# A change to a kernel

A Trainium2 kernel in Tile. Each change is traced through the code before it is run; then its result is given, and at the end why.

## The inputs

The reference program's inputs, by name, type and shape:

~~~text
x: float32 [2708, 512]
adj: float32 [2708, 2708]
L0_gnn_W: float32 [512, 512]
L0_gnn_b: float32 [512]
L2_gnn_W_sa: float32 [512, 512]
L2_gnn_a_sa: float32 [1, 1024]
L2_gnn_W_gcnb: float32 [512, 512]
L2_gnn_b_gcnb: float32 [512]
L2_gnn_Wa: float32 [1, 1024]
L2_gnn_ba: float32 [1]
L2_gnn_Wb: float32 [1, 1024]
L2_gnn_bb: float32 [1]
L3_gnn_weight: float32 [512, 512]
~~~

## The kernel

This version passes the check below. Parts that the changes do not touch are left out, as marked.

~~~python
from contextlib import ExitStack, contextmanager
import concourse.bass as bass
import concourse.tile as tile
from concourse import mybir
from concourse.masks import make_identity
from concourse._compat import with_exitstack
F32 = mybir.dt.float32
F32R = mybir.dt.float32r
BF16 = mybir.dt.bfloat16
F16 = mybir.dt.float16
I32 = mybir.dt.int32
AF = mybir.ActivationFunctionType
ALU = mybir.AluOpType
AX = mybir.AxisListType
PSUM = bass.MemoryType.PSUM
DRAM = bass.MemoryType.DRAM
P = 128
LN_EPS = 1e-5
HEAD_EPS = 1e-12
SUM_EPS = 1e-5
SLOPE = 0.01
MASKED = 1e30
WHOLE128 = 1.5 * 2.0**30
ROOM = (0, 9, 8, 7, 7, 6, 6, 6, 5, 5, 5, 5, 5, 4, 4, 4, 4, 4, 4, 4, 4, 1)
DIRECT = {1: (0, 1), 2: (0,), 3: (0,), 5: (0,), 8: (0,), 9: (0,),
          13: (0,), 14: (0,), 15: (0,), 16: (0,), 17: (0,)}
GROUPS = (
    (1,), (2, 3), (4, 5, 6), (7, 8, 9), (10, 11, 12), (13, 14, 15), (16, 17, 18), (19, 20), (21,),
)
WHOLE3 = 5
AHEAD3 = 5
FETCHES3 = 3
def over_partitions(row: bass.AP, n: int):
    return bass.AP(tensor=row.tensor, offset=row.offset, ap=[[0, P], [1, n]])
@with_exitstack
def dense_layers(
    ctx: ExitStack,
    tc: tile.TileContext,
    x: bass.AP,
    adj: bass.AP,
    adj_t: bass.AP,
    w0_t: bass.AP,
    b0: bass.AP,
    w_sa: bass.AP,
    a_sa: bass.AP,
    w_gcnb: bass.AP,
    b_gcnb: bass.AP,
    wa: bass.AP,
    ba: bass.AP,
    wb: bass.AP,
    bb: bass.AP,
    w3_t: bass.AP,
    out: bass.AP,
):
    nc = tc.nc
    N, D = x.shape
    KC = D // P
    NB = -(-N // P)
    W = 2 * P
    NG = -(-N // W)
    CH = 3
    NFULL = N // P
    AHEAD = 6
    PREP = 2
    def rows(b: int) -> int:
        return min(P, N - b * P)
    def width(g: int) -> int:
        return min(W, N - g * W)
    def blocks(g: int):
        return [b for b in (2 * g, 2 * g + 1) if b < NB]
    parts = [(j, min(CH, NFULL - j), P) for j in range(0, NFULL, CH)]
    if N % P:
        parts.append((NFULL, 1, N % P))
    NPART = len(parts)
    PER_LAYER = NG * NPART
    const = ctx.enter_context(tc.tile_pool(name="const", bufs=1))
    feat = ctx.enter_context(tc.tile_pool(name="feat", bufs=1))
    fa_ctx = ctx.enter_context(ExitStack())
    stream = ctx.enter_context(tc.tile_pool(name="stream", bufs=AHEAD + 1))
    work = ctx.enter_context(tc.tile_pool(name="work", bufs=2))
    small = ctx.enter_context(tc.tile_pool(name="small", bufs=4))
    ps_mm = ctx.enter_context(tc.tile_pool(name="ps_mm", bufs=6, space=PSUM))
    ps_sm = ctx.enter_context(tc.tile_pool(name="ps_sm", bufs=2, space=PSUM))
    fb = [feat.tile([P, D], F32, tag=f"fb{b}", name=f"fb{b}") for b in range(NB)]
    fc = [feat.tile([P, D], F32, tag=f"fc{b}", name=f"fc{b}") for b in range(NB)]
    fa_pool = fa_ctx.enter_context(tc.tile_pool(name="feat_a", bufs=1))
    fa = [fa_pool.tile([P, D], F32, tag=f"fa{b}", name=f"fa{b}") for b in range(NB)]
    ident = const.tile([P, P], F32, name="ident")
    make_identity(nc, ident)
    ident_b = const.tile([P, P], BF16, name="ident_b")
    nc.vector.tensor_copy(ident_b, ident)
    ones = const.tile([P, 1], F32, name="ones")
    nc.vector.memset(ones, 1.0)
    half = const.tile([P, NB], F32, name="half")
    nc.vector.memset(half, 0.5)
    neg_half = const.tile([P, 1], F32, name="neg_half")
    nc.vector.memset(neg_half, -0.5)
    b0_row = const.tile([P, D], F32, name="b0_row")
    nc.scalar.dma_start(b0_row, over_partitions(b0, D))
    bg_row = const.tile([P, D], F32, name="bg_row")
    nc.scalar.dma_start(bg_row, over_partitions(b_gcnb, D))
    ba_col = const.tile([P, 1], F32, name="ba_col")
    nc.scalar.dma_start(ba_col, over_partitions(ba, 1))
    bb_col = const.tile([P, 1], F32, name="bb_col")
    nc.scalar.dma_start(bb_col, over_partitions(bb, 1))
    row_sum = const.tile([P, NB], F32, name="row_sum")
    row_cnt = const.tile([P, NB], F32, name="row_cnt")
    dinv = const.tile([P, NB], F32, name="dinv")
    head = const.tile([P, NB], F32, name="head")
    rdeg = const.tile([P, NB], F32, name="rdeg")
    nc.vector.memset(row_sum, 1.0)
    nc.vector.memset(row_cnt, 1.0)
    cols = const.tile([P, NB, 6], F32, name="cols")
    nc.vector.memset(cols, 1.0)
    chunk_of = {}
    issued = [0]
    def load_until(k: int):
        while issued[0] <= min(k, 4 * PER_LAYER - 1):
            i = issued[0]
            g, part = divmod(i % PER_LAYER, NPART)
            j0, nj, r = parts[part]
            w = width(g)
            t = stream.tile([P, CH, W], F32, tag="adj", name=f"adj{i}")
            nc.sync.dma_start(
                t[:r, :nj, :w],
                adj_t[j0 * P : j0 * P + (nj - 1) * P + r, g * W : g * W + w].rearrange(
                    "(j p) i -> p j i", p=r
                ),
            )
            chunk_of[i] = t
            issued[0] += 1
    def run_layer(layer: int, products, prep, finish):
        base = layer * PER_LAYER
        ready = {}
        acc = {}
        for k in range(PER_LAYER):
            for q in range(k, min(k + PREP, PER_LAYER - 1) + 1):
                if q not in ready:
                    load_until(base + q + (AHEAD - PREP))
                    ready[q] = prep(*divmod(q, NPART), chunk_of.pop(base + q))
            g, part = divmod(k, NPART)
            operands = ready.pop(k)
            if part == 0:
                acc = {
                    b: [ps_mm.tile([P, D], F32, tag="mm", name=f"l{layer}_{n}_{b}") for n in products]
                    for b in blocks(g)
                }
            j0, nj, r = parts[part]
            for jj in range(nj):
                j = j0 + jj
                for ib, b in enumerate(blocks(g)):
                    m = rows(b)
                    for ps, terms in zip(acc[b], operands):
                        for n, (lhs, rhs) in enumerate(terms):
                            nc.tensor.matmul(
                                ps[:m, :],
                                lhs[:r, jj, ib * P : ib * P + m],
                                rhs[j][:r, :],
                                start=(j == 0 and n == 0),
                                stop=(j == NB - 1 and n == len(terms) - 1),
                            )
            if part == NPART - 1:
                for b in blocks(g):
                    finish(b, *acc[b])
    def transposed(pool, src, b: int, dt, eye, name: str):
        m = rows(b)
        ps = ps_sm.tile([P, KC, P], dt, tag="sm", name=f"{name}p{b}")
        for k in range(KC):
            nc.tensor.transpose(ps[:, k, :m], src[:m, k * P : (k + 1) * P], eye[:m, :m])
        t = pool.tile([P, KC, P], dt, tag=name, name=f"{name}{b}", bufs=2)
        nc.scalar.copy(t[:, :, :m], ps[:, :, :m])
        return t
    def project(xt, b: int, weight, name: str):
        m = rows(b)
        ps = ps_mm.tile([P, D], F32, tag="mm", name=f"{name}{b}")
        for k in range(KC):
            nc.tensor.matmul(
                ps[:m, :], xt[:, k, :m], weight[:, k, :], start=(k == 0), stop=(k == KC - 1)
            )
        return ps
    def as_row(dst, src, name: str):
        for b0_ in range(0, NB, KC):
            ps = ps_sm.tile([P, KC * P], F32, tag="sm", name=f"{name}{b0_}")
            n = 0
            for b in range(b0_, min(b0_ + KC, NB)):
                m = rows(b)
                nc.tensor.transpose(
                    ps[:, n : n + m], src(b)[:m].to_broadcast([m, P]), ident[:m, :m]
                )
                n += m
            nc.scalar.copy(dst[:, b0_ * P : b0_ * P + n], ps[:, :n])
    def layernorm(dst, t, m: int, name: str):
        st = small.tile([P, 6], F32, tag="st", name=f"st_{name}")
        nc.vector.bn_stats(st[:m], t[:m])
        mv = small.tile([P, 2], F32, tag="mv", name=f"mv_{name}")
        nc.vector.bn_aggr(mv[:m], st[:m])
        rs = small.tile([P, 1], F32, tag="rs", name=f"rs_{name}")
        nc.vector.tensor_scalar(rs[:m], mv[:m, 1:2], LN_EPS, None, op0=ALU.add)
        nc.gpsimd.tensor_tensor(rs[:m], rs[:m], neg_half[:m], op=ALU.pow)
        nc.vector.tensor_scalar(
            dst[:m], t[:m], mv[:m, 0:1], rs[:m], op0=ALU.subtract, op1=ALU.mult
        )
    def weights(dst, src):
        nc.scalar.dma_start(dst, src.rearrange("(k p) o -> p k o", p=P))
    with tc.tile_pool(name="pre0", bufs=1) as pre:
        w0 = pre.tile([P, KC, D], F32, name="w0")
        weights(w0, w0_t)
        for b in range(NB):
            m = rows(b)
            nc.scalar.dma_start(fb[b][:m], x[b * P : b * P + m, :])
            ar = pre.tile([P, N], F32, tag="arow", name=f"arow{b}", bufs=2)
            nc.sync.dma_start(ar[:m], adj[b * P : b * P + m, :])
            xt = transposed(pre, fb[b], b, F32, ident, "xt0_")
            ps = project(xt, b, w0, "y0_")
            nc.scalar.activation(ar[:m], ar[:m], AF.Copy, accum_out=row_sum[:m, b : b + 1])
            nc.vector.tensor_scalar(
                ar[:m], ar[:m], 0.0, 0.0, op0=ALU.is_gt, op1=ALU.add,
                accum_out=row_cnt[:m, b : b + 1],
            )
            dc = dinv[:m, b : b + 1]
            nc.vector.tensor_scalar(dc, row_sum[:m, b : b + 1], 1.0, None, op0=ALU.add)
            nc.gpsimd.tensor_tensor(dc, dc, neg_half[:m], op=ALU.pow)
            nc.vector.tensor_scalar(fc[b][:m], ps[:m], dc, None, op0=ALU.mult)
            nc.vector.tensor_tensor(fb[b][:m], fb[b][:m], b0_row[:m], op=ALU.add)
        nc.gpsimd.tensor_tensor(head, row_cnt, half, op=ALU.pow)
        nc.vector.tensor_scalar(head, head, HEAD_EPS, None, op0=ALU.max)
        nc.vector.reciprocal(head, head)
        nc.vector.tensor_tensor(rdeg, row_cnt, head, op=ALU.mult)
        nc.vector.tensor_tensor(rdeg, rdeg, row_sum, op=ALU.add)
        nc.vector.reciprocal(rdeg, rdeg)
    def finish0(b, ps):
        m = rows(b)
        t = work.tile([P, D], F32, tag="t", name=f"t0_{b}")
        nc.vector.tensor_tensor(t[:m], ps[:m], fc[b][:m], op=ALU.add)
        nc.vector.scalar_tensor_tensor(
            t[:m], t[:m], dinv[:m, b : b + 1], fb[b][:m], op0=ALU.mult, op1=ALU.add
        )
        layernorm(fa[b], t, m, f"0_{b}")
    run_layer(0, ["y"], lambda g, part, a: [[(a, fc)]], finish0)
    with tc.tile_pool(name="l1", bufs=1) as l1:
        head_row = l1.tile([P, N], F32, name="head_row")
        as_row(head_row, lambda b: head[:, b : b + 1], "head_")
        def prep1(g, part, a):
            j0, nj, r = parts[part]
            w = width(g)
            inc = l1.tile([P, CH, W], F32, tag="inc", name=f"inc{g}_{part}", bufs=PREP + 2)
            row = head_row[:r, None, g * W : g * W + w].to_broadcast([r, nj, w])
            av = a[:r, :nj, :w]
            nc.vector.scalar_tensor_tensor(
                inc[:r, :nj, :w], av, 0.0, row, op0=ALU.is_gt, op1=ALU.mult
            )
            nc.vector.tensor_tensor(inc[:r, :nj, :w], inc[:r, :nj, :w], av, op=ALU.add)
            return [[(inc, fa)]]
        def finish1(b, ps):
            m = rows(b)
            t = work.tile([P, D], F32, tag="t", name=f"t1_{b}")
            nc.vector.scalar_tensor_tensor(
                t[:m], ps[:m], rdeg[:m, b : b + 1], fa[b][:m], op0=ALU.mult, op1=ALU.add
            )
            layernorm(fb[b], t, m, f"1_{b}")
        run_layer(1, ["e"], prep1, finish1)
    with tc.tile_pool(name="l2", bufs=1) as l2:
        sl_row = l2.tile([P, N], F32, name="sl_row")
        with tc.tile_pool(name="pre2", bufs=1) as pre:
            wsa = pre.tile([P, KC, D], F32, name="wsa")
            weights(wsa, w_sa)
            wg = pre.tile([P, KC, D], F32, name="wg")
            weights(wg, w_gcnb)
            a_rows = pre.tile([P, 2 * D], F32, name="a_rows")
            nc.scalar.dma_start(a_rows, over_partitions(a_sa, 2 * D))
            vrows = pre.tile([4 * KC, P], F32, name="vrows")
            nc.scalar.dma_start(vrows[: 2 * KC], wa.rearrange("o (c q) -> (o c) q", q=P))
            nc.scalar.dma_start(vrows[2 * KC :], wb.rearrange("o (c q) -> (o c) q", q=P))
            vec = pre.tile([P, 6, KC], F32, name="vec")
            pv = ps_sm.tile([P, KC * P], F32, tag="sm", name="pv")
            nc.tensor.transpose(pv[:, : 4 * KC], vrows, ident[: 4 * KC, : 4 * KC])
            nc.vector.tensor_copy(vec[:, 0:4, :].rearrange("p t k -> p (t k)"), pv[:, : 4 * KC])
            for s in range(2):
                for k in range(KC):
                    scr = work.tile([P, D], F32, tag="t", name=f"scr{s}_{k}")
# ... lines 281 to 284 left out
            for b in range(NB):
# ... lines 286 to 289 left out
                pc = ps_sm.tile([P, KC * P], F32, tag="sm", name=f"pc{b}")
# ... lines 291 to 300 left out
        with tc.tile_pool(name="main2", bufs=2) as main:
            sums = {}
            def prep2(g, part, a):
# ... lines 304 to 306 left out
                if part == 0:
                    sums[g] = [
                        main.tile([P, W], F32, tag=f"sum_{n}", name=f"sum_{n}{g}") for n in "eab"
                    ]
                se, sa, sb = sums[g]
                z = main.tile([P, CH, W], F32, tag="z", name=f"z{g}_{part}", bufs=2)
# ... lines 313 to 319 left out
                e = main.tile([P, CH, W], F32, tag="e", name=f"e{g}_{part}", bufs=PREP + 2)
# ... lines 321 to 339 left out
            def finish2(b, p_b, p_a):
                m = rows(b)
                g, ib = divmod(b, 2)
                pc = ps_sm.tile([P, KC * P], F32, tag="sm", name=f"ps2_{b}")
# ... lines 344 to 347 left out
                att = small.tile([P, 4], F32, tag="att", name=f"att{b}")
# ... lines 349 to 355 left out
                t = work.tile([P, D], F32, tag="t", name=f"t2_{b}")
# ... lines 357 to 368 left out
    l3 = ctx.enter_context(tc.tile_pool(name="l3", bufs=1))
    xw = [l3.tile([P, D], F32R, tag=f"xw{b}", name=f"xw{b}") for b in range(NB)]
    with tc.tile_pool(name="pre3", bufs=1) as pre:
        bw = pre.tile([P, KC, D], BF16, name="bw")
        for k in range(KC):
            w3 = pre.tile([P, D], F32, tag="w3", name=f"w3_{k}")
            nc.scalar.dma_start(w3, w3_t[k * P : (k + 1) * P, :])
            neg = pre.tile([P, D], F32, tag="neg", name=f"neg{k}")
# ... lines 377 to 380 left out
        for b in range(NB):
            m = rows(b)
            bx = pre.tile([P, D], BF16, tag="bx", name=f"bx{b}", bufs=2)
# ... lines 384 to 387 left out
    def prep3(g, part, a):
        j0, nj, r = parts[part]
        w = width(g)
        av = a[:r, :nj, :w]
        hi = l3.tile([P, CH, W], F32R, tag="hi", name=f"hi{g}_{part}", bufs=PREP + 2)
        lo = l3.tile([P, CH, W], F32R, tag="lo", name=f"lo{g}_{part}", bufs=PREP + 2)
        nc.scalar.copy(hi[:r, :nj, :w], av)
        nc.vector.tensor_tensor(
            lo[:r, :nj, :w], av, hi[:r, :nj, :w].bitcast(F32), op=ALU.subtract
        )
        return [[(lo, xw), (hi, xw)]]
    def finish3(b, ps):
        m = rows(b)
        t = work.tile([P, D], F32, tag="t", name=f"t3_{b}")
        nc.vector.scalar_tensor_tensor(
            t[:m], ps[:m], 0.0, fb[b][:m], op0=ALU.max, op1=ALU.add
        )
        o = work.tile([P, D], F32, tag="o", name=f"o{b}")
        layernorm(o, t, m, f"3_{b}")
        nc.scalar.dma_start(out[b * P : b * P + m, :], o[:m])
    run_layer(3, ["o"], prep3, finish3)
@with_exitstack
def sparse_layers(ctx, tc, x, adj, adj_t, w0_t, b0, w_sa, a_sa, w_gcnb, b_gcnb, wa, ba, wb, bb, w3_t,
                  out, over):
    nc = tc.nc
    N, D = x.shape
    KC = D // P
    NB = -(-N // P)
    PAD = N
    FW = D + 4
    def rows(b: int) -> int:
        return min(P, N - b * P)
    def direct(b: int):
        return tuple(range(NB)) if b == 0 else DIRECT.get(b, ())
    def tiles(b: int) -> int:
        return len(direct(b)) + ROOM[b]
    const = ctx.enter_context(tc.tile_pool(name="s_const", bufs=1))
    feat = ctx.enter_context(tc.tile_pool(name="s_feat", bufs=1))
    small = ctx.enter_context(tc.tile_pool(name="s_small", bufs=4))
    dram = ctx.enter_context(tc.tile_pool(name="s_dram", bufs=1, space=DRAM))
    f = [feat.tile([P, FW], F32, tag=f"f{b}", name=f"f{b}") for b in range(NB)]
    f0_other = feat.tile([P, FW], F32, tag="f0_other", name="f0_other")
    first = [f[0], f0_other]
    packed = [feat.tile([P, NB, P], F32, tag="a0", name="a0")] + [
        feat.tile([P, tiles(b), rows(b)], F32, tag=f"a{b}", name=f"a{b}") for b in range(1, NB)
    ]
    index_of = {
        g[0]: const.tile([P, sum(ROOM[b] for b in g)], I32, tag=f"i{g[0]}", name=f"i{g[0]}")
# ... lines 436 to 441 left out
    y_rows = dram.tile([PAD + P, D], F32, tag="y_rows", name="y_rows")
    x1_rows = dram.tile([PAD + P, D], F32, tag="x1_rows", name="x1_rows")
    x2_rows = dram.tile([PAD + P, FW], F32, tag="x2_rows", name="x2_rows")
    xw_rows = dram.tile([PAD + P, D], F16, tag="xw_rows", name="xw_rows")
    ident = const.tile([P, P], F32, name="s_ident")
    make_identity(nc, ident)
    ones = const.tile([P, 1], F32, name="s_ones")
    nc.vector.memset(ones, 1.0)
    ones_b = const.tile([P, 1], BF16, name="s_ones_b")
    nc.vector.memset(ones_b, 1.0)
    neg_half = const.tile([P, 1], F32, name="s_neg_half")
    nc.vector.memset(neg_half, -0.5)
    row_sum = const.tile([P, NB], F32, name="s_row_sum")
    nc.vector.memset(row_sum, 1.0)
    dinv = const.tile([P, NB], F32, name="s_dinv")
    rdeg = const.tile([P, NB], F32, name="s_rdeg")
    found = const.tile([P, NB], F32, name="s_found")
    nc.vector.memset(found, 0.0)
    dia = const.tile([P, NB], F32, name="s_dia")
    dia_own = const.tile([P, NB], F32, name="s_dia_own")
    nc.vector.memset(dia_own, 0.0)
    dia_pos = const.tile([P, NB], F32, name="s_dia_pos")
    own0 = const.tile([P, NB], F32, name="s_own0")
    own1 = const.tile([P, NB], F32, name="s_own1")
    head0_row = const.tile([P, P], F32, name="s_head0_row")
    vl_row = const.tile([P, D], F32, name="s_vl_row")
    for t in (*f, f0_other):
        nc.vector.memset(t[:, D + 1 :], 0.0)
    def own_by_itself(b: int) -> bool:
        return b not in direct(b)
    def gathered(pool, dst_w: int, src, b: int, i: int, dtype=F32):
        t = pool.tile([P, FW if dst_w > D else D], dtype, tag="xg", name=f"xg{b}_{i}")
        nc.gpsimd.indirect_dma_start(
            out=t[:, :dst_w], out_offset=None, in_=src[:, :],
            in_offset=bass.IndirectOffsetOnAxis(ap=index[b][:, i : i + 1], axis=0),
        )
        return t
    @contextmanager
    def in_order():
# ... lines 481 to 485 left out
        for i in traced[start:]:
            if i.engine in ahead:
                tc.add_manual_dep(
# ... lines 489 to 495 left out
    def rsqrt_of(dst, v, m: int, n: int, name: str):
        r = small.tile([P, 2, 4], F32, tag="rsqs", name=f"rsqs_{name}")
        r0, r1 = r[:m, 0, :n], r[:m, 1, :n]
        nc.scalar.activation(r0, v, AF.Sqrt)
        newton(dst, v, r0, r1, n)
    def newton(dst, v, r0, r1, n: int):
        nc.vector.reciprocal(r0, r0)
        if n == 1:
            nc.vector.scalar_tensor_tensor(r1, r0, v, r0, op0=ALU.mult, op1=ALU.mult)
        else:
            nc.vector.tensor_tensor(r1, r0, v, op=ALU.mult)
            nc.vector.tensor_tensor(r1, r1, r0, op=ALU.mult)
        nc.vector.tensor_scalar(r1, r1, -0.5, 1.5, op0=ALU.mult, op1=ALU.add)
        nc.vector.tensor_tensor(dst, r0, r1, op=ALU.mult)
    def layernorm(dst, t, m: int, name: str, on_pool: bool = False, on_act: bool = False):
        st = small.tile([P, 6], F32, tag="st", name=f"st_{name}")
        nc.vector.bn_stats(st[:m], t[:m])
        mv = small.tile([P, 2], F32, tag="mv", name=f"mv_{name}")
        nc.vector.bn_aggr(mv[:m], st[:m])
        rs = small.tile([P, 2], F32, tag="rs", name=f"rs_{name}")
# ... lines 516 to 531 left out
    ps_mm = l01_ps.enter_context(tc.tile_pool(name="s_ps_mm", bufs=2, reuse_waits="tile", space=PSUM))
    l0_ps = ctx.enter_context(ExitStack())
    ps_t = l0_ps.enter_context(
        tc.tile_pool(name="s_ps_t", bufs=1, side="right", reuse_waits="tile", space=PSUM)
    )
    ps_s = l0_ps.enter_context(
        tc.tile_pool(name="s_ps_s", bufs=1, side="right", reuse_waits="tile", space=PSUM)
    )
    l01 = ctx.enter_context(ExitStack())
    heads = l01.enter_context(tc.tile_pool(name="s_heads", bufs=1, reuse_waits="tile"))
    head_row = heads.tile([P, N], F32, name="s_head_row")
    with tc.tile_pool(name="s_pre", bufs=1) as pre:
        TM = max(ROOM)
        TS = max(sum(ROOM[b] for b in g) for g in GROUPS)
        GM = max(len(g) for g in GROUPS)
        NT = NB + 3
        CUT = (NB // 2) * P
        arows = {}
        row_sums = pre.tile([P, NB, 2], F32, name="s_row_sums")
        def place_of_x(b: int):
            return f[b] if b else first[1]
        def load(b: int):
            m = rows(b)
            arows[b] = []
            for c0, c1 in ((0, CUT), (CUT, N)):
                ar = pre.tile([P, CUT], F32, tag="arow", name=f"arow{b}_{c0}", bufs=4)
                nc.sync.dma_start(ar[:m, : c1 - c0], adj[b * P : b * P + m, c0:c1])
                arows[b].append(ar[:m, : c1 - c0])
        def load_x(b: int):
            m = rows(b)
            nc.sync.dma_start(place_of_x(b)[:m, :D], x[b * P : b * P + m, :])
            nc.sync.dma_start(packed[0][:m, b, :], adj_t[b * P : b * P + m, 0:P])
# ... lines 564 to 567 left out
        w0 = pre.tile([P, KC, D], F32, name="s_w0")
        nc.scalar.dma_start(w0, w0_t.rearrange("(k p) o -> p k o", p=P))
        zero = pre.tile([P, D], F32, tag="y", name="s_zero", bufs=3)[:, :P]
# ... lines 571 to 577 left out
        masked = pre.tile([P, FW - D], F32, name="s_masked")
# ... lines 579 to 582 left out
        tri = pre.tile([P, P], F32, name="s_tri")
# ... lines 584 to 588 left out
        step = pre.tile([P, P], BF16, name="s_step")
# ... lines 590 to 593 left out
        off_dia = pre.tile([P, P], BF16, name="s_off_dia")
        nc.vector.tensor_scalar(off_dia, ident, 0.0, None, op0=ALU.is_equal)
        slot = pre.tile([P, TM * P], mybir.dt.int16, name="s_slot")
        nc.gpsimd.iota(slot, pattern=[[1, TM * P]], base=0, channel_multiplier=0)
        turn_i = pre.tile([P, TM], I32, name="s_turn_i")
        nc.gpsimd.iota(turn_i, pattern=[[P, TM]], base=1, channel_multiplier=1)
        order = pre.tile([P, TM], F32, name="s_order")
        nc.vector.tensor_copy(order, turn_i)
        start_i = pre.tile([P, NB], I32, name="s_start_i")
        nc.gpsimd.iota(start_i, pattern=[[P, NB]], base=-PAD, channel_multiplier=0)
        start = pre.tile([P, NB], F32, name="s_start")
        nc.vector.tensor_copy(start, start_i)
        lane_i = pre.tile([P, GM], I32, name="s_lane_i")
        nc.gpsimd.iota(lane_i, pattern=[[0, GM]], base=0, channel_multiplier=1)
        lane = pre.tile([P, GM], BF16, name="s_lane")
        nc.vector.tensor_copy(lane, lane_i)
        keep = pre.tile([P, GM, NB], BF16, name="s_keep")
        nc.vector.memset(keep, 1.0)
        nc.vector.memset(keep[:, :, 0:1], 0.0)
        def sum_rows(b: int):
            m = rows(b)
            for h, ar in enumerate(arows[b]):
                unused = pre.tile([P, CUT], mybir.dt.uint8, tag="unused", name=f"unused{b}_{h}", bufs=1)
                nc.scalar.activation(
                    unused[:m, : ar.shape[1]], ar, AF.Copy, accum_out=row_sums[:m, b, h : h + 1]
                )
        def degree(b: int):
            m = rows(b)
            deg = small.tile([P, 1], F32, tag="deg", name=f"deg{b}")
            nc.vector.scalar_tensor_tensor(
                deg[:m], row_sums[:m, b, 0:1], 1.0, row_sums[:m, b, 1:2], op0=ALU.add, op1=ALU.add
            )
            degree_of[b] = deg
        degree_of = {}
        def root(b: int):
            m = rows(b)
            deg = degree_of[b]
            root_ = small.tile([P, 2], F32, tag="root", name=f"root{b}")
            nc.scalar.activation(root_[:m, 0:1], deg[:m], AF.Sqrt)
            degree_of[b] = (deg, root_)
        def inverse_root(b: int):
            m = rows(b)
            deg, root_ = degree_of.pop(b)
            newton(dinv[:m, b : b + 1], deg[:m], root_[:m, 0:1], root_[:m, 1:2], 1)
        search = {}
        group_of = {b: g for g in GROUPS for b in g}
        def mark(b: int):
# ... lines 641 to 643 left out
            if i == 0:
                find = ps_s.tile([P, D], F32, tag="find", name=f"find{b}", bufs=2)
# ... lines 646 to 651 left out
            mask = pre.tile([P, NB * P], BF16, tag="mask", name=f"mask{b}", bufs=2)
            nc.vector.memset(mask[:, N:], 0.0)
            for ar, c0 in zip(arows[b], (0, CUT)):
# ... lines 655 to 658 left out
                if own_by_itself(b) and 0 <= own < ar.shape[1]:
# ... lines 660 to 663 left out
                    scr = small.tile([P, P], F32, tag="dia", name=f"dia{b}", bufs=1)
# ... lines 665 to 675 left out
        def own_diagonal(b: int):
            if own_by_itself(b):
                g, m = group_of[b], rows(b)
                nc.vector.scalar_tensor_tensor(
                    dia_own[:m, b : b + 1], search[g]["hits"][:m, g.index(b), b : b + 1], 0.0,
                    dia[:m, b : b + 1], op0=ALU.is_equal, op1=ALU.mult,
                )
        def count(g):
            b0_, G = g[0], len(g)
            hit = small.tile([P, GM, NB], BF16, tag="hit", name=f"hit{b0_}")
            nc.vector.tensor_scalar(hit[:, :G], search[g]["hits"], 0.0, None, op0=ALU.is_gt)
            turn = small.tile([P, GM, NB], F32, tag="turn", name=f"turn{b0_}")
# ... lines 688 to 693 left out
            table = small.tile([P, GM, NT], BF16, tag="table", name=f"table{b0_}")
# ... lines 695 to 697 left out
        def count_partitions(g):
            b0_, G = g[0], len(g)
            nc.tensor.matmul(
                search[g]["before"], tri, found[:, b0_ : b0_ + G], start=True, stop=True
            )
        def steps_of(g):
            b0_, G = g[0], len(g)
            table, diff = search[g]["table"], search[g]["diff"]
            base = small.tile([P, 2, GM], F32, tag="base", name=f"base{b0_}")
            nc.vector.tensor_copy(base[:, 0, :G], search[g]["before"])
# ... lines 708 to 718 left out
        def look_up(g):
            b0_, G = g[0], len(g)
            base, diff = search[g]["base"], search[g]["diff"]
            steps = small.tile([P, GM, NT], BF16, tag="steps", name=f"steps{b0_}")
            nc.scalar.copy(steps[:, :G], diff.rearrange("p (g c) -> p g c", g=G))
            looked = ps_s.tile([P, D], F32, tag="looked", name=f"looked{b0_}", bufs=1)
            T = sum(ROOM[b] for b in g)
            lv = looked[:, : T * NT].rearrange("p (t c) -> p t c", t=T)
            after = pre.tile([P, TS * P], BF16, tag="after", name=f"after{b0_}", bufs=1)
# ... lines 728 to 740 left out
        def keep_looked(g):
            T = sum(ROOM[b] for b in g)
            look = pre.tile([P, TS, NT], F32, tag="look", name=f"look{g[0]}", bufs=2)
            nc.scalar.copy(look[:, :T], search[g]["looked"])
            search[g]["look"] = look
        def list_nodes(g):
            b0_ = g[0]
            T = sum(ROOM[b] for b in g)
            look = search.pop(g)["look"]
            own = small.tile([P, TS], F32, tag="turns", name=f"turns{b0_}")
# ... lines 751 to 770 left out
            row_at = small.tile([P, TS], I32, tag="row_at", name=f"row_at{b0_}")
# ... lines 772 to 785 left out
        def fetch(n: int):
            for b, t, row in to_fetch[:n]:
                nc.gpsimd.indirect_dma_start(
                    out=packed[b][:, t + len(direct(b)), :], out_offset=None, in_=adj_t,
                    in_offset=bass.IndirectOffsetOnAxis(ap=row, axis=0), element_offset=b * P,
                )
            del to_fetch[:n]
        sum0 = ps_mm.tile([P, D], F32, tag="sum0", name="l0_0", bufs=1)
        summed = []
        x_t, y_of = {}, {}
        def transpose_x(b: int):
            m = rows(b)
            xr = place_of_x(b)
            pt = ps_t.tile([P, KC, P], F32, tag="t", name=f"pt0_{b}")
            for k in range(KC):
                nc.tensor.transpose(pt[:, k, :m], xr[:m, k * P : (k + 1) * P], ident[:m, :m])
            x_t[b] = pt
        def keep_transposed(b: int):
            m = rows(b)
            pt = x_t[b]
            xt = pre.tile([P, KC, P], F32, tag="xt", name=f"xt0_{b}", bufs=2)
            nc.scalar.copy(xt[:, :, :m], pt[:, :, :m])
            x_t[b] = xt
        def project0(b: int):
            m = rows(b)
            xt = x_t.pop(b)
            ps = ps_mm.tile([P, D], F32, tag="mm", name=f"y{b}")
            for k in range(KC):
                nc.tensor.matmul(
                    ps[:m], xt[:, k, :m], w0[:, k, :], start=(k == 0), stop=(k == KC - 1)
                )
            y_of[b] = ps
        def scale0(b: int):
            m = rows(b)
            ps = y_of[b]
            y = f[0] if b == 0 else pre.tile([P, D], F32, tag="y", name=f"yt{b}", bufs=3)
            nc.scalar.activation(y[:m, :D], ps[:m], AF.Copy, scale=dinv[:m, b : b + 1])
            nc.scalar.dma_start(y_rows[b * P : b * P + m, :], y[:m, :D])
            y_of[b] = y
        def fold(b: int):
            m = rows(b)
            y, xr = y_of[b], place_of_x(b)
            nc.vector.scalar_tensor_tensor(
                own0[:m, b : b + 1], dia_own[:m, b : b + 1], 1.0, dinv[:m, b : b + 1],
                op0=ALU.add, op1=ALU.mult,
            )
            nc.vector.tensor_tensor(xr[:m, :D], xr[:m, :D], b0_row[:m], op=ALU.add)
            nc.vector.scalar_tensor_tensor(
                xr[:m, :D], y[:m, :D], own0[:m, b : b + 1], xr[:m, :D], op0=ALU.mult, op1=ALU.add
            )
        def grow0(b: int):
            y, m = y_of.pop(b), rows(b)
            nc.tensor.matmul(
                sum0, packed[0][:m, b, :], y[:m, :D], start=(not summed),
                stop=(len(summed) == NB - 1),
            )
            summed.append(b)
        def add_row_sums(g):
            b0_, n, m = g[0], len(g), rows(g[0])
            nc.vector.tensor_tensor(
                row_sum[:m, b0_ : b0_ + n], row_sums[:m, b0_ : b0_ + n, 0],
                row_sums[:m, b0_ : b0_ + n, 1], op=ALU.add,
            )
        counts_of = {}
        def count_positive(g, pool):
            b0_, G, m = g[0], len(g), rows(g[0])
            hr = ps_s.tile([P, D], F32, tag="find", name=f"hr{b0_}", bufs=2)
# ... lines 853 to 858 left out
            for k, b in enumerate(g):
                n, nd = tiles(b), len(direct(b))
                valid = small.tile([P, TM], BF16, tag="valid", name=f"valid{b}")
                nc.vector.tensor_scalar(valid[:, : ROOM[b]], index[b], PAD, None, op0=ALU.is_lt)
                pos = pool.tile([P, max(ROOM) + 2, P], BF16, tag="pos", name=f"pos{b}", bufs=1)
# ... lines 864 to 870 left out
        def head_steps(g):
            b0_, G, m = g[0], len(g), rows(g[0])
            at = slice(b0_, b0_ + G)
            hd = small.tile([P, 3, GM], F32, tag="hd", name=f"hd{b0_}")
            h0, h1, cv = (hd[:m, c, :G] for c in range(3))
            r = small.tile([P, 2, GM], F32, tag="root", name=f"root_h{b0_}")
            r0, r1 = r[:m, 0, :G], r[:m, 1, :G]
            def counts():
                add_row_sums(g)
                if g == (0,):
                    nc.vector.tensor_tensor(cv, counts0[:, 0:1], counts0[:, 1:2], op=ALU.add)
                else:
                    nc.vector.tensor_tensor(
                        cv, counts_of[g][:m, D - GM : D - GM + G], dia_pos[:m, at], op=ALU.add
                    )
                nc.vector.tensor_scalar(h1, cv, HEAD_EPS**2, None, op0=ALU.max)
            def roots():
                nc.scalar.activation(r0, h1, AF.Sqrt)
            def shares():
                newton(h0, h1, r0, r1, G)
                nc.vector.tensor_tensor(h1, cv, h0, op=ALU.mult)
                nc.vector.tensor_tensor(h1, h1, row_sum[:m, at], op=ALU.add)
                nc.vector.reciprocal(rdeg[:m, at], h1)
                if g == (0,):
                    counts_of[g] = ps_s.tile([P, D], F32, tag="find", name="hr0", bufs=2)
                    return
                nc.vector.tensor_tensor(own1[:m, at], h0, dia_pos[:m, at], op=ALU.mult)
                nc.vector.tensor_tensor(own1[:m, at], own1[:m, at], dia_own[:m, at], op=ALU.add)
                nc.vector.tensor_tensor(own1[:m, at], own1[:m, at], rdeg[:m, at], op=ALU.mult)
                nc.vector.tensor_scalar(own1[:m, at], own1[:m, at], 1.0, None, op0=ALU.add)
            def spread():
                hr = counts_of[g]
                for k in range(G):
                    nc.tensor.transpose(
                        hr[:, k * m : (k + 1) * m], hd[:m, 0, k : k + 1].to_broadcast([m, P]),
                        ident[:m, :m],
                    )
            def keep_heads():
                hr = counts_of.pop(g)
                dst = head0_row if g == (0,) else head_row[:, b0_ * P : b0_ * P + G * m]
                nc.scalar.copy(dst, hr[:, : G * m])
            return [counts, roots, shares, spread, keep_heads]
        counts0 = small.tile([P, 2], F32, tag="counts", name="counts0", bufs=1)
        def count_block0():
            for h, ar in enumerate(arows.pop(0)):
                nc.vector.tensor_scalar(
                    ar, ar, 0.0, 0.0, op0=ALU.is_gt, op1=ALU.add, accum_out=counts0[:, h : h + 1]
                )
        last_at = {g: arrival.index(g[-1]) for g in GROUPS}
        NTURN = len(arrival)
        def came(at: int):
            return arrival[at] if 0 <= at < NTURN else None
        def each(action, at: int):
            if 0 <= at < NTURN:
                action(arrival[at])
        def turn(at: int):
            step_of = {at - last_at[g]: g for g in GROUPS}
            def chain(action, since: int):
                if since in step_of:
                    action(step_of[since])
# ... lines 931 to 957 left out
        room = pre.tile([1, NB], F32, name="s_room")
        for b in range(NB):
            nc.vector.memset(room[:, b : b + 1], float(P * ROOM[b]))
        tot = ps_s.tile([P, D], F32, tag="find", name="tot", bufs=2)
        nc.tensor.matmul(tot[0:1, :NB], ones, found, start=True, stop=True)
        n_over = pre.tile([1, 1], F32, name="s_n_over")
# ... lines 964 to 966 left out
    work = ctx.enter_context(tc.tile_pool(name="s_work", bufs=2, side="right", reuse_waits="tile"))
    w2 = ctx.enter_context(ExitStack())
    wp = w2.enter_context(tc.tile_pool(name="s_w2", bufs=1, side="right", reuse_waits="tile"))
    wsa = wp.tile([P, KC, D], F32, name="s_wsa")
    bw = wp.tile([P, KC, D], BF16, name="s_bw")
    vr_row = wp.tile([P, D], F32, name="s_vr_row")
    sequence = [0, 1, NB - 1, *range(2, NB - 1)]
    def features(b: int, i: int, old0):
        j = direct(b)[i]
        return f[j] if j else old0
    sum1 = ps_mm.tile([P, D], F32, tag="sum1", name="l1_0", bufs=1)
    with tc.tile_pool(name="s_l0", bufs=10, reuse_waits="tile") as lp:
        a_row = lp.tile([P, 2, D], F32, tag="a_row", name="s_a_row", bufs=1)
        vec = lp.tile([P, 2, KC], F32, tag="vec", name="s_vec", bufs=1)
        def attention_loads():
            nc.scalar.dma_start(wsa, w_sa.rearrange("(k p) o -> p k o", p=P))
            for s in range(2):
                nc.scalar.dma_start(
                    a_row[:, s, :], over_partitions(a_sa[0, s * D : (s + 1) * D], D)
                )
        def attention_columns(s: int):
            for k in range(KC):
                scr = lp.tile([P, D], F32, tag="scr", name=f"scr{s}_{k}", bufs=1)
                nc.vector.scalar_tensor_tensor(
                    scr, wsa[:, k, :], 1.0, a_row[:, s, :], op0=ALU.mult, op1=ALU.mult,
                    accum_out=vec[:, s, k : k + 1],
                )
        def attention_rows():
            for s, row in enumerate((vl_row, vr_row)):
                pv = ps_t.tile([P, KC, P], F32, tag="t", name=f"pv{s}")
                for k in range(KC):
                    nc.tensor.transpose(
                        pv[:, k, :], vec[:, s, k : k + 1].to_broadcast([P, P]), ident
                    )
                nc.scalar.copy(row.rearrange("p (k i) -> p k i", i=P), pv)
        def signs(k: int):
            w3 = work.tile([P, D], F32, tag="xb", name=f"s_w3_{k}")
            nc.scalar.dma_start(w3, w3_t[k * P : (k + 1) * P, :])
            neg = lp.tile([P, D], F32, tag="scr", name=f"s_neg{k}", bufs=1)
            nc.vector.tensor_scalar(neg, w3, 0.0, None, op0=ALU.is_lt)
            nc.vector.scalar_tensor_tensor(
                bw[:, k, :], w3, 0.0, neg, op0=ALU.is_gt, op1=ALU.subtract
            )
        nc.vector.memset(own1[:, 0:1], 1.0)
        grown1 = []
        def grow1(j: int):
            r = rows(j)
            inc = lp.tile([P, P], F32, tag="inc0", name=f"inc0_{j}", bufs=2)
# ... lines 1015 to 1030 left out
        def several(*actions):
            def act():
                for a in actions:
                    a()
            return act
# ... lines 1036 to 1045 left out
        for at, b in enumerate(sequence):
            m = rows(b)
            if b:
# ... lines 1049 to 1052 left out
                for i, j in enumerate(direct(b)):
                    if j == b:
                        own = lp.tile([P, D], F32, tag="own", name=f"y_own{b}", bufs=1)
# ... lines 1056 to 1060 left out
                ps = ps_mm.tile([P, D], F32, tag="mm", name=f"l0_{b}")
# ... lines 1062 to 1070 left out
            t = work.tile([P, D], F32, tag="t", name=f"t0_{b}")
# ... lines 1072 to 1082 left out
    wp2 = w2.enter_context(tc.tile_pool(name="s_w22", bufs=1, side="right", reuse_waits="tile"))
    vrows = wp2.tile([2 * KC, P], F32, name="s_vrows")
    nc.scalar.dma_start(vrows[:KC], wa[0, :D].rearrange("(c q) -> c q", q=P))
    nc.scalar.dma_start(vrows[KC:], wb[0, :D].rearrange("(c q) -> c q", q=P))
    bab = wp2.tile([P, 2], F32, name="s_bab")
    nc.scalar.dma_start(bab[:, 0:1], over_partitions(ba, 1))
    nc.scalar.dma_start(bab[:, 1:2], over_partitions(bb, 1))
    own_row = wp2.tile([P, 2, D], F32, name="s_own_row")
    nc.scalar.dma_start(own_row[:, 0, :], over_partitions(wa[0, D:], D))
    nc.scalar.dma_start(own_row[:, 1, :], over_partitions(wb[0, D:], D))
    bg_row = wp2.tile([P, D], F32, name="s_bg_row")
    nc.scalar.dma_start(bg_row, over_partitions(b_gcnb, D))
    wg = wp2.tile([P, KC, D], F32, name="s_wg")
    nc.scalar.dma_start(wg, w_gcnb.rearrange("(k p) o -> p k o", p=P))
    wab = wp2.tile([P, 2, KC], F32, name="s_wab")
    l2_ps = ctx.enter_context(ExitStack())
    ps_acc = l2_ps.enter_context(
        tc.tile_pool(name="s_ps_acc", bufs=2, side="right", reuse_waits="tile", space=PSUM)
    )
    state = {}
    def old_new(b: int):
        return (f[b], f[b]) if b else (first[0], first[1])
    def open_block(b: int, pool, ps_pool, tag: str):
        m = rows(b)
        old, _ = old_new(b)
        own = small.tile([P, 5], F32, tag="own", name=f"own{b}")
        for c, row in enumerate((vl_row, own_row[:, 0, :], own_row[:, 1, :])):
            scr = work.tile([P, D], F32, tag="xb", name=f"scr2_{b}_{c}")
# ... lines 1111 to 1115 left out
        slp = ps_pool.tile([P, KC * P], F32, tag=tag, name=f"slp{b}")
        nc.tensor.transpose(slp[:, :m], own[:m, 0:1].to_broadcast([m, P]), ident[:m, :m])
        sl = pool.tile([P, P], F32, tag="sl", name=f"sl{b}")
        nc.vector.tensor_copy(sl[:, :m], slp[:, :m])
        esum = pool.tile([P, P], F32, tag="esum", name=f"esum{b}")
        state[b] = {"own": own, "sl": sl, "esum": esum, "src": {}, "ae": {}, "parts": []}
    def weights_of(ev, av, sl, a, scores, name: str):
        n = len(scores)
        for i, score in enumerate(scores):
            nc.scalar.activation(ev[:, i, :], sl, AF.Identity, bias=score)
        nc.vector.scalar_tensor_tensor(ev, ev, SLOPE, ev, op0=ALU.mult, op1=ALU.max)
        nc.vector.tensor_scalar(av, a, 0.0, MASKED, op0=ALU.is_equal, op1=ALU.mult)
        nc.vector.tensor_tensor(ev, ev, av, op=ALU.add)
        nc.scalar.activation(ev, ev, AF.Exp, scale=-1.0)
    def add_products(b: int, src, ae, r: int, is_first: bool, is_last: bool):
        m = rows(b)
        acc = state[b]["acc"]
        for k in range(KC):
            nc.tensor.matmul(
                acc[:, k, :].rearrange("p (h i) -> p h i", h=2)[:, :, :m],
                src[:r, k * P : (k + 1) * P], ae[:r, :, :m],
                start=(is_first and k % 2 == 0), stop=(is_last and k % 2 == 1),
            )
    def finish1(b: int, ps):
        m = rows(b)
        old, new = (f[b], f[b]) if b else (first[1], first[0])
        t = work.tile([P, D], F32, tag="t", name=f"t1_{b}")
# ... lines 1143 to 1152 left out
    with tc.tile_pool(name="s_l1", bufs=8, reuse_waits="tile") as lp:
        pv = ps_mm.tile([P, D], F32, tag="mm", name="pv2")
        nc.tensor.transpose(pv[:, : 2 * KC], vrows, ident[: 2 * KC, : 2 * KC])
        nc.vector.tensor_copy(wab.rearrange("p t k -> p (t k)"), pv[:, : 2 * KC])
        def grow2(j: int, n: int):
            r = rows(j)
            st = state[0]
            ae = lp.tile([P, 2, P], F32, tag="ae0", name=f"ae0_{j}", bufs=2)
# ... lines 1161 to 1172 left out
        for at, b in enumerate(sequence):
            m = rows(b)
            if b:
# ... lines 1176 to 1178 left out
                ps = ps_mm.tile([P, D], F32, tag="mm", name=f"l1_{b}")
                for i0 in range(0, len(src), 4):
                    n = min(4, len(src) - i0)
                    a = packed[b][:, i0 : i0 + n, :]
                    inc = lp.tile([P, 4, P], F32, tag="inc", name=f"inc{b}_{i0}", bufs=3)
# ... lines 1184 to 1197 left out
            if at == 1:
                open_block(0, wp2, ps_mm, "mm")
                state[0]["acc"] = ps_acc.tile([P, KC, 2 * P], F32, tag="acc", name="acc0")
# ... lines 1201 to 1204 left out
    xw0 = feat.tile([P, D], F32R, tag="xw0", name="xw0")
    with tc.tile_pool(name="s_l2o", bufs=1, reuse_waits="tile") as op, \
            tc.tile_pool(name="s_l2", bufs=2, reuse_waits="tile") as lp, \
            tc.tile_pool(name="s_ps_pr", bufs=2, reuse_waits="tile", space=PSUM) as ps_pr, \
            tc.tile_pool(name="s_ps_s2", bufs=2, reuse_waits="tile", space=PSUM) as ps_s2:
        ident_b = op.tile([P, P], BF16, name="s_ident_b")
        nc.vector.tensor_copy(ident_b, ident)
        CH = 3
        def parts_of_sums(b: int):
            runs = [(i, min(CH, tiles(b) - i)) for i in range(0, tiles(b), CH)]
            return ([None] if own_by_itself(b) else []) + runs
        def prepare(b: int, c: int):
# ... lines 1217 to 1220 left out
            if run is None:
                own = st["own"]
                ae = lp.tile([P, 2, P], F32, tag="aeo", name=f"aeo{b}", bufs=2)
# ... lines 1224 to 1249 left out
            ae = lp.tile([P, CH, 2, P], F32, tag="ae", name=f"ae{b}_{i0}", bufs=3)
# ... lines 1251 to 1263 left out
            else:
                part = lp.tile([P, P], F32, tag="part", name=f"part{b}_{i0}")
# ... lines 1266 to 1270 left out
        def gathered_2(b: int, t: int):
            g = lp.tile([P, FW], F32, tag="xg", name=f"xg2_{b}_{t}", bufs=7)
            nc.gpsimd.indirect_dma_start(
                out=g, out_offset=None, in_=x2_rows[:, :],
                in_offset=bass.IndirectOffsetOnAxis(ap=index[b][:, t : t + 1], axis=0),
            )
            return g
        def accumulate(b: int, c: int):
            m = rows(b)
            st = state[b]
            if c == 0:
                st["acc"] = ps_acc.tile([P, KC, 2 * P], F32, tag="acc", name=f"acc{b}")
# ... lines 1283 to 1292 left out
        def project2(b: int):
# ... lines 1294 to 1296 left out
            pt = op.tile([P, KC, 2, P], F32, tag="pt", name=f"pt2_{b}", bufs=1)
# ... lines 1298 to 1302 left out
            pc = ps_s2.tile([P, KC * P], F32, tag="sm", name=f"pc{b}")
# ... lines 1304 to 1308 left out
            ph = ps_pr.tile([P, D], F32, tag="pr", name=f"ph{b}")
            pg = ps_pr.tile([P, D], F32, tag="pr", name=f"pg{b}")
# ... lines 1311 to 1316 left out
        def finish2(b: int):
# ... lines 1318 to 1321 left out
            att = small.tile([P, 4], F32, tag="att", name=f"att{b}")
# ... lines 1323 to 1330 left out
            t = work.tile([P, D], F32, tag="t", name=f"t2_{b}")
# ... lines 1332 to 1343 left out
            bx = op.tile([P, D], BF16, tag="bx", name=f"bx{b}", bufs=2)
            nc.vector.tensor_scalar(bx[:m], new[:m, :D], 0.0, None, op0=ALU.is_gt)
            st["bx"] = bx
        def sign_product(b: int):
            m = rows(b)
            bx = state.pop(b)["bx"]
            tb = ps_s2.tile([P, KC, P], BF16, tag="sm", name=f"tb{b}")
            for k in range(KC):
                nc.tensor.transpose(tb[:, k, :m], bx[:m, k * P : (k + 1) * P], ident_b[:m, :m])
            xt = op.tile([P, KC, P], BF16, tag="xt3", name=f"xt3_{b}", bufs=2)
            nc.scalar.copy(xt[:, :, :m], tb[:, :, :m])
            px = ps_pr.tile([P, D], F32, tag="pr", name=f"px{b}")
# ... lines 1356 to 1361 left out
            xw = op.tile([P, D], F16, tag="xw", name=f"xw{b}", bufs=2)
# ... lines 1363 to 1365 left out
        def open_and_list(b: int):
            open_block(b, lp, ps_s2, "sm")
            state[b]["parts"] = parts_of_sums(b)
# ... lines 1369 to 1371 left out
        for at, b in enumerate(order2):
# ... lines 1373 to 1396 left out
    with tc.tile_pool(name="s_l3", bufs=11, reuse_waits="tile") as lp, \
            tc.tile_pool(name="s_ps_w", bufs=1, reuse_waits="tile", space=PSUM) as ps_w, \
            tc.tile_pool(name="s_ps_3", bufs=3, reuse_waits="tile", space=PSUM) as ps_3:
        W3 = WHOLE3 * P
        CH3 = 4
        PW = max(CH3 * P, W3)
        def halves_of(a, r: int, w: int, name: str):
            p = lp.tile([P, 2, PW], F32R, tag="parts", name=f"p{name}", bufs=4)
            low, high = p[:r, 0, :w], p[:r, 1, :w]
            nc.scalar.copy(high, a)
            nc.vector.tensor_tensor(low, a, high.bitcast(F32), op=ALU.subtract)
            return p
        turn = [0]
        def widened(t, r: int, name: str):
            g = lp.tile([P, D], F32R, tag="wide", name=f"w{name}", bufs=4)
            turn[0] += 1
            if turn[0] % 3 == 0:
                nc.vector.tensor_copy(g[:r], t[:r])
            else:
                nc.scalar.copy(g[:r], t[:r])
            return g
        moments = []
        def finish3(b: int, ps, more: bool):
# ... lines 1420 to 1422 left out
            t = work.tile([P, D], F32, tag=("t", "xb")[k], name=f"t3_{b}")
# ... lines 1424 to 1426 left out
            st = small.tile([P, 6], F32, tag="st", name=f"st_3_{b}")
            nc.vector.bn_stats(st[:m], t[:m])
            mv = moments[0][2] if k else small.tile([P, 2, 2], F32, tag="mv3", name=f"mv_3_{b}")
# ... lines 1430 to 1434 left out
            rs = small.tile([P, 2, 2], F32, tag="rs3", name=f"rs_3_{b}")
# ... lines 1436 to 1449 left out
        def gather3(b: int):
            sources3[b] = [gathered(lp, D, xw_rows, b, t, F32R) for t in range(ROOM[b])]
        order3 = [NB - 1, *range(WHOLE3, NB - 1)]
        gather3(order3[0])
        gather3(order3[1])
        whole = [ps_w.tile([P, D], F32, tag=f"w{b}", name=f"l3_{b}") for b in range(WHOLE3)]
        def whole_tile(j: int):
            r = rows(j)
            if j:
                g = lp.tile([P, D], F16, tag="xs", name=f"xs{j}", bufs=4)
# ... lines 1460 to 1463 left out
            a = lp.tile([P, W3], F32, tag="aw", name=f"aw{j}", bufs=4)
            nc.sync.dma_start(a[:r], adj_t[j * P : j * P + r, :W3])
            p = halves_of(a[:r], r, W3, f"w{j}")
            for b in range(WHOLE3):
                for h in range(2):
                    nc.tensor.matmul(
# ... lines 1470 to 1472 left out
        j = 0
        while j < AHEAD3:
            whole_tile(j)
            j += 1
        due = 0
        for at, b in enumerate(order3):
            m = rows(b)
            xo = lp.tile([P, D], F16, tag="xo", name=f"xo{b}", bufs=3)
# ... lines 1481 to 1485 left out
            ps = ps_3.tile([P, D], F32, tag="mm", name=f"l3_{b}")
            dp = lp.tile([P, 2, P], F32R, tag="dp", name=f"dp{b}", bufs=2)
# ... lines 1488 to 1512 left out
            if j == NB and whole and len(moments) == 1:
                finish3(WHOLE3 - len(whole), whole.pop(0), False)
            due += ROOM[b]
            while j < NB and due >= FETCHES3:
                whole_tile(j)
                j += 1
                due -= FETCHES3
@with_exitstack
def kernel_body(
# ... lines 1522 to 1538 left out
):
    nc = tc.nc
    args = (x, adj, adj_t, w0_t, b0, w_sa, a_sa, w_gcnb, b_gcnb, wa, ba, wb, bb, w3_t, out)
    flag = ctx.enter_context(tc.tile_pool(name="flag", bufs=1))
    over = flag.tile([1, 1], I32, name="over")
# ... lines 1544 to 1550 left out
):
# ... lines 1552 to 1572 left out
    for name, a in given.items():
        a = np.ascontiguousarray(a)
        arrays[f"in_{name}_dram"] = a
        args.append(
            nc.dram_tensor(
# ... lines 1578 to 1580 left out
    args.append(nc.dram_tensor("out_dram", x.shape, F32, kind="ExternalOutput").ap())
# ... lines 1582 to 1586 left out
~~~

## The check

Each version is built for the chip and then run in the instruction-level simulator with its race detector on. The run must end, and the outputs must be finite and agree with the reference within bounds. A version can fail by a data race, a semaphore race, a deadlock, NaN or inf, wrong values, a read of memory that it has not written, or a refusal by the build. The simulator fills memory that was never written with NaN and refuses most reads of bytes that still belong to an earlier tile. Tile gives a tile its slot at its first write; tiles of one tag take their slots in the order in which the code first writes them, while other ready work may be reordered; a deadlock over slots is found when the kernel is built.

## Change 1, to the kernel above

~~~diff
--- before.py
+++ after.py
@@ -27,9 +27,9 @@
 GROUPS = (
     (1,), (2, 3), (4, 5, 6), (7, 8, 9), (10, 11, 12), (13, 14, 15), (16, 17, 18), (19, 20), (21,),
 )
-WHOLE3 = 5
-AHEAD3 = 5
-FETCHES3 = 3
+WHOLE3 = 4
+AHEAD3 = 4
+FETCHES3 = 3.5
 def over_partitions(row: bass.AP, n: int):
     return bass.AP(tensor=row.tensor, offset=row.offset, ap=[[0, P], [1, n]])
 @with_exitstack
~~~

### Trace

1. The diff has one hunk and three constants. `WHOLE3` goes 5 to 4, touching `W3`, `PW`, the PSUM tags `w{b}`, tag `aw`, tag `parts`, `order3`, and the index passed to `finish3`. `AHEAD3` goes 5 to 4, which sets how many `whole_tile` calls precede the loop. `FETCHES3` goes 3 to 3.5, the pace of later calls. No dense code changes.

2. Sizes. `ROOM` has 22 entries and ends in 1, so NB = 22 on the sparse path. `W3` falls from 640 to 512. `PW = max(CH3 * P, W3)` = max(512, 512) = 512. A run of `CH3` = 4 packed tiles needs at most 4 * 128 = 512 columns, so `parts` still holds it. `a[:r]` is `[r, 512]` and the source `adj_t[..., :W3]` is 512 wide: equal. SBUF shrinks by 4 * 512 bytes for `aw` and 4 * 2 * 512 bytes for `parts`. Space closes.

3. PSUM. With D = 512 (one bank per tile, as the one-bank `[P, KC, P]` uses suggest), `ps_w` has four banks instead of five and `ps_3` has three: 7 of 8. Each whole accumulator keeps its own tag and bank, so the zero region of its first matmul, which the Trainium skill's PSUM page gives as the whole bank on the written quadrants, reaches no neighbour.

4. Is each block produced exactly once? `order3 = [NB - 1, *range(WHOLE3, NB - 1)]` becomes 21, 4, 5, ..., 20: 18 blocks. Whole blocks are 0 to 3. Together 22, no gap and no repeat.

5. Can block 4 be treated as a gathered block? `DIRECT` has no key 4, so `direct(4)` is () and `own_by_itself(4)` is true, the same kind as 6, 7 and 10, which already take this path. `packed[4]` has `tiles(4)` = 7 tiles in `s_feat`, a pool open to the end. `index[4]` comes from `const` tiles by `index_of`. `dia_own` column 4 is written by `own_diagonal(4)`. All are already filled for layers 0 to 2. The runs of 4 are 4 and 3. Lines 1488 to 1512 are left out.

6. Does prefetching block 4 exhaust tag `xg`? `gather3(21)` makes 1 tile and `gather3(4)` makes 7: 8 slots of 11, before any consumer exists. The passing order made 1 + 6 = 7. A further gather of block 5 adds 6, giving 14, so three of those tiles wait for releases: block 21's, then two of block 4's. Those releases come from reads of tiles already fetched, on another engine than the Pool queue that issues the gathers; no printed line makes such a read wait on block 5's gather. The place of that gather (lines 1481 to 1485) is unseen. The shown dependencies form no cycle.

7. Do all whole tiles get issued? j starts at 4, so 18 calls remain, needing 18 * 3.5 = 63. Trip 21: due 1, j 4. Trip 4: 8, two calls, due 1, j 6. Trip 5: 7, two, due 0, j 8. Trip 6: one, due 2.5, j 9. Trip 7: 8.5, two, due 1.5, j 11. Trip 8: 6.5, one, due 3, j 12. Trip 9: 8, two, due 1, j 14. Trip 10: one, 2.5, j 15. Trip 11: 7.5, two, 0.5, j 17. Trip 12: one, 2, j 18. Trip 13: 6, one, 2.5, j 19. Trip 14: 6.5, one, 3, j 20. Trip 15: 7, two, 0, j 22. Halves are exact in floating point, so `due >= FETCHES3` at 3.5 holds. The value is only compared and subtracted, never an index.

8. Are all four wholes finished? The printed drain is `if j == NB and whole and len(moments) == 1`, one per trip, now possible from trip 16. Taking one `finish3` per trip before it, with block 21 closed alone and the rest paired by two: after trip 15, 13 blocks are done, `moments` is empty, no drain. Trips 16, 17, 18 and 19 each have one and drain one: four, exactly enough. If the left-out lines finish the previous block instead, paired by two from block 21 on, 13 are done at trip 16, so trips 16 to 19 drain four and blocks 19 and 20 pair. Both readings empty `whole`.

9. Do the old constants agree with that model? j reached 22 after trip 14. Trip 15 had 12 finished and one in `moments`; trips 15 to 19 drained five. It fits. `WHOLE3 - len(whole)` now gives 0, 1, 2, 3, matching the popped tiles.

10. Accumulation: all 22 values of j feed each whole bank before `finish3`, since the guard requires j == NB. The start and stop flags in lines 1470 to 1472 are left out; their loop still covers j = 0 to 21.

11. Weighing: no fault follows from the printed lines. The riskiest access is the drain of the last whole bank, closed by j reaching 22 in trip 15 with exactly enough trips left that have one in `moments`; next is block 4's seven gathers, closed by 8 of 11 slots initially. The forecast is a pass, with doubt left in the unseen finish and gather lines.

Verdict before the run: it passes the check (chance of passing: 90 in 100).

### Result

The version passed the check.

## Why change 1 passed

A near version produced NaN or inf:

~~~text
output 0 (2708, 512): relative error nan (under 2e-2 is asked for); farthest at (128, 0): nan for -0.6184443235397339; 262144 of 1386496 elements are not finite
~~~

From that version to this one:

~~~diff
--- before.py
+++ after.py
@@ -28,6 +28,6 @@
     (1,), (2, 3), (4, 5, 6), (7, 8, 9), (10, 11, 12), (13, 14, 15), (16, 17, 18), (19, 20), (21,),
 )
-WHOLE3 = 5
-AHEAD3 = 3
+WHOLE3 = 4
+AHEAD3 = 4
 FETCHES3 = 3.5
 def over_partitions(row: bass.AP, n: int):
~~~

The whole blocks leave PSUM through one printed place, `if j == NB and whole and len(moments) == 1`, at most once per trip of `for at, b in enumerate(order3)`. So j must reach 22 while enough trips whose own `finish3` leaves `len(moments) == 1` remain. In the passing version `AHEAD3` = 4 and `FETCHES3` = 3.5 bring j to 22 at the end of trip b = 15. Counting each trip's own block as finished before the test, block 21 closes alone and blocks 4 to 15 pair by two; b = 16, 17, 18 and 19 each leave one in `moments` and drain the four blocks of `WHOLE3` = 4.

The near version has five whole blocks and starts at j = 3. There j reaches 22 only at the end of b = 18. At b = 19 `moments` holds one and block 0 alone drains; b = 20, the last of `order3`, closes its own block at once and drains nothing. Blocks 1 to 4 are never finished. The message fits: 4 * 128 * 512 = 262144 elements are not finite, and the one it names, (128, 0), is the first element of block 1. The deciding rule is in the code; the NaN comes from the checker's fill of output rows nobody wrote. The first kernel, with 5, 5 and 3, has j at 22 after b = 14 and drains five in b = 15 to 19.

On a chip. No chip run of this version is shown, and a pass in the simulator leaves that open.

The trace in hindsight. The forecast was right. Steps 7 and 8 decided it: j = 22 at the end of trip 15, then four drains for four whole blocks. Step 9 calibrated the same count on the old constants, and the recount agrees. Step 8 rested on left-out lines and kept two readings of when a block is finished. The near version's message separates them: finishing the previous block instead, paired by two from block 21 on, would have drained two whole blocks there, while exactly four blocks are missing, so the first reading holds. Step 6 left the place of the later gather open; the pass settles that the build finds no deadlock over the `xg` slots.

To carry over. When a change alters how many accumulators a software-paced loop drains, or the pace that gates the drain, run the pacing counter to the last trip and count the remaining trips whose guard holds, parity included, against the number still to drain.
